# A change to a kernel

A Trainium2 kernel in raw Bass. Each change is traced through the code before it is run; then its result is given, and at the end why.

## The inputs

From the reference program:

~~~python
kernel_name = 'mk_gnn_preln_d4_gnn_r8_d1b5dc'
~~~

The reference program's inputs, by name, type and shape:

~~~text
x: float32 [384, 1024]
src: int32 [6144]
dst: int32 [6144]
edge_type_5: int32 [6144]
edge_type_8: int32 [6144]
edge_weight: float32 [6144]
L0_gnn_edge_type_weights: float32 [4]
L0_gnn_wq: float32 [1024, 1024]
L0_gnn_bq: float32 [1024]
L0_gnn_wk: float32 [1024, 1024]
L0_gnn_bk: float32 [1024]
L0_gnn_wv: float32 [1024, 1024]
L0_gnn_bv: float32 [1024]
L0_gnn_wiq: float32 [1024, 1024]
L0_gnn_biq: float32 [1024]
L0_gnn_wik: float32 [1024, 1024]
L0_gnn_bik: float32 [1024]
L0_gnn_wiv: float32 [1024, 1024]
L0_gnn_biv: float32 [1024]
L0_gnn_wo: float32 [1024, 1024]
L0_gnn_bo: float32 [1024]
L1_gnn_weight: float32 [8, 1024, 1024]
L1_gnn_root: float32 [1024, 1024]
L1_gnn_bias: float32 [1024]
L1_gnn_w_gate: float32 [2048, 1024]
L1_gnn_b_gate: float32 [1024]
L2_gnn_W_self0: float32 [1024, 1024]
L2_gnn_W_neigh0: float32 [1024, 1024]
L2_gnn_b0: float32 [1024]
L2_gnn_W_self1: float32 [1024, 1024]
L2_gnn_W_neigh1: float32 [1024, 1024]
L2_gnn_b1: float32 [1024]
L3_gnn_bias: float32 [1024]
~~~

## The kernel

This version passes the check below. Parts that the changes do not touch are left out, as marked.

~~~python
from contextlib import ExitStack
import concourse.bass as bass
from concourse import mybir
ALU = mybir.AluOpType
ACT = mybir.ActivationFunctionType
AX = mybir.AxisListType
F32 = mybir.dt.float32
F32R = mybir.dt.float32r
I32 = mybir.dt.int32
P = 128
RING = 4
EPS = 1e-5
MASKED = -1e30
def need(eng, sem, value):
    if not (isinstance(value, int) and value <= 0):
        eng.wait_ge(sem, value)
# ... lines 17 to 23 left out
def build(nc, x, src, dst, et5, et8, ew, etw, wq, bq, wk, bk, wv, bv, wiq, biq, wik, bik, wiv, biv,
          wo, bo, rel_w, root, bias1, w_gate, b_gate, w_self0, w_neigh0, b0, w_self1, w_neigh1, b1,
          bias3, out):
    N, D = x.shape
    E = src.shape[0]
    R = rel_w.shape[0]
    H = 16
    DH = D // H
    NT = N // P
    KT = D // P
    EC = E // P
    HALF = D // 2
    SCALE = float(DH) ** -0.5
# ... lines 37 to 42 left out
    with ctx:
        def sb(name, shape, dt, scope=ctx):
            return scope.enter_context(nc.sbuf_tensor(name, shape, dt))
# ... lines 46 to 51 left out
        mask = sb("mask", [P, NT, N], F32)
# ... lines 53 to 56 left out
        e_col = sb("e_col", [P, 4, EC], F32)
# ... lines 58 to 60 left out
        spare = sb("spare", [P, 2, EC], F32)
# ... lines 62 to 64 left out
        moved = sb("moved", [P, 3, EC], F32)
# ... lines 66 to 93 left out
        with ExitStack() as scope:
            acts = sb("acts", [P, 4, 2, KT, N], F32R, scope)
        with ExitStack() as scope:
            sb("places_0_2", [P, 3, 2, KT, N], F32R, scope)
            pt = [sb(f"pt_{s}", [P, 2, NT, N], F32R, scope) for s in ("hi", "lo")]
            rinv_cols = sb("rinv_cols", [P, 2, NT, P], F32, scope)
            sb("rest_of_place_3", [P, 2 * KT * N - 4 * NT * N - 2 * NT * P], F32, scope)
            v_st = sb("v_st", [P, 2, 2, NT, P], F32R, scope)
            nmax = sb("nmax", [P, 4, NT], F32, scope)
            rsum = sb("rsum", [P, 4, NT], F32, scope)
            rinv = sb("rinv", [P, 2, NT], F32, scope)
        v_rows = acts[:, 2, :, :, :].rearrange("p s k n -> p s (k n)").rearrange(
            "p s (t d) -> p s t d", t=NT)
        o_f = rows_b[:, :, :].rearrange("p r c -> p (r c)").rearrange("p (b n) -> p b n", b=H // 2)
# ... lines 108 to 111 left out
        sc = [sc_x[:, i, :, :] for i in range(2)] + [sc_more[:, i, :, :] for i in range(2)]
# ... lines 113 to 132 left out
        ps = ctx.enter_context(nc.psum_tensor("ps", [P, 8, 512], F32))
        names = """x_in edges_in etw_in bcol_in brow_in out_stored
            rows_stored mask_based tables_zeroed weights_zeroed mask_in weight_in
            ident_made order_made spare_made zeros_made ones_made mask_base_made
            key_made edge_rows edges_turned edge_cols edges_moved met_made rows_free
# ... lines 138 to 141 left out
            tile_turned weight_turned w_hi w_lo w_used out_hi out_lo
            v_cleared v_made v_turned v_hi v_lo
            scores_ready scores_read exp_ready sum_inverted
            probs_turned pt_hi pt_lo pv_done spread_made spread_read pair_made pair_hi pair_lo last_lo
# ... lines 146 to 150 left out
        S = {n: sem(n) for n in names}
# ... lines 152 to 159 left out
        T_WO = 6 * KT
# ... lines 161 to 164 left out
        T_S0 = T_GU + KT
        T_N0 = T_S0 + KT
        T_S1 = T_N0 + KT
        T_N1 = T_S1 + KT
        T_END = T_N1 + KT
# ... lines 170 to 176 stand in the diff
            return ps[:, 2 + 2 * nt + k0 // 4:2 + 2 * nt + k1 // 4, :].rearrange("p b (k n) -> p (b k) n", n=P)
        H_FIRST = (3, 7, 13, 21, 25)
        H_ALL = (4, 10, 16, 22, 25)
        KEY, REL_KEY, KEY_T, TYPE = range(4)
        def use_of_slot(g, j):
            return (g * (KT // RING) + (j // RING + 1)) * 16 + (PIECES - 1) * 16 * (T_WO // RING)
        def use_in_pieces(g, j):
            return (g * (KT // RING) + (j // RING + 1)) * 16 * PIECES
        def landed(eng, signals, c):
            for q in range(GROUP):
                need(eng, signals[q], 16 * ((c - q + GROUP - 1) // GROUP))
        def others(c):
            g = c // GROUP % (CHUNKS // GROUP)
            return slice(GROUP * P * g, GROUP * P * (g + 1)), slice(P * (GROUP - 1 - c % GROUP),
                                                                    P * (2 * GROUP - 1 - c % GROUP))
        def hold(eng):
            eng.sem_inc(S["held_vec"] if eng is nc.vector else S["held_pool"], 1)
        block = ctx.enter_context(nc.Block())
        @block.sync
        def _(sp_):
            x_rows = x.rearrange("(t p) d -> p t d", p=P)
            for nt in range(NT):
                sp_.dma_start(xres[:, nt, :], x_rows[:, nt, :]).then_inc(x_part[nt], 16)
            def key_rows(s):
                need(sp_, S["rows_free"], s - RING + 1)
                sp_.dma_start(rows_b[:, s % RING, :],
                              rows_d[s // R, s % R * CHUNKS * P:(s % R + 1) * CHUNKS * P].partition_broadcast(P))\
                   .then_inc(rows_in[s % RING], 16)
            def weight_rows(r):
                for f, row in enumerate((rows_d[0], ew)):
# ... lines 207 to 215 left out
            def load(t0, rows_of, n):
                def four(i4):
                    for s in range(RING):
                        t = t0 + i4 + s
                        if t0 >= T_ROOT + RING:
                            sp_.wait_ge(S["w_lo"], t - RING + 1)
                        elif t0 >= T_WO + RING:
                            sp_.wait_ge(S["weight_turned"], t - T_WO - RING + 1)
# ... lines 224 to 228 left out
                else:
                    with sp_.Fori(0, n) as i:
# ... lines 231 to 233 left out
            def load_in_pieces(g, of_tile, before):
                for j in range(KT):
                    before(g * KT + j)
                    need(sp_, S["tile_turned"], g * KT + j - RING + 1)
                    for b in range(PIECES):
                        sp_.dma_start(raw[j % RING][32 * b:32 * b + 32, :].rearrange("o (c f) -> o c f", c=4),
# ... lines 240 to 259 stand in the diff
                    sp_.dma_start(plane(count_d, t // 2 - 6), zeros).then_inc(S["tables_zeroed"], 16)
                if t == 2 * (R + 6):
                    sp_.dma_start(plane(weight_d, 0), zeros).then_inc(S["weights_zeroed"], 16)
            for g, w in enumerate((wq, wk, wv)):
                load_in_pieces(g, w.rearrange("(c j o) (b f) -> j b o c f", c=4, j=KT, b=PIECES), tables)
            def stage_v(o):
                d0 = DH * (o % 2)
                sp_.wait_ge(S["v_hi"], o // 2 + 1)
                sp_.wait_ge(S["v_lo"], o // 2 + 1)
                need(sp_, S["pv_done"], o - 1)
                sp_.dma_start(v_st[:, o % 2, :, :, d0:d0 + DH].bitcast(F32),
                              v_rows[:, :, :, DH * o:DH * o + DH].bitcast(F32)).then_inc(v_staged[o % 2], 16)
            for g, w in enumerate((wiq, wik, wiv)):
                load_in_pieces(g + 3, w.rearrange("(j c o) (b f) -> j b o c f", j=KT, c=4, b=PIECES), tables)
            load(T_WO, rows(wo), 1)
            landed(sp_, mask_scattered, EC)
            sp_.dma_start(mask[:, :, :], plane(mask_d, 0)).then_inc(S["mask_in"], 16)
            for o in range(H):
                stage_v(o)
            load(T_WO + RING, lambda i: wo[bass.ds((i + RING) * P, P), :], 1)
# ... lines 280 to 287 stand in the diff
            weight_rows(1)
            load(T_ROOT + RING, lambda i: root[bass.ds((i + RING) * P, P), :], 1)
            def load_relation(r):
                for k in range(KT):
# ... lines 292 to 295 left out
                    sp_.wait_ge(S["w_lo"], t - RING + 1)
# ... lines 297 to 302 left out
            sp_.dma_start(mask[:, :, :], plane(weight_d, 0)).then_inc(S["weight_in"], 16)
# ... lines 304 to 315 left out
        def _(pe):
            def turn_edges():
                pe.wait_ge(S["edge_rows"], 1)
                for f in range(4):
                    mm = pe.transpose(ps[:, 0, EC * f:EC * f + EC], e_row[:, f, :], ident[0:EC, 0:EC])
                mm.then_inc(S["edges_turned"], 1)
            def turn(y, source, f):
                need(pe, S["turn_lo"], y - 1)
                for nt in range(NT):
                    mm = pe.transpose(ps[:, 6 + y % 2, P * nt:P * nt + P],
                                      source[:, nt, P * f:P * f + P], ident[:, :])
                mm.then_inc(S["turned"], 1)
            def turn_weight(g, j):
                pe.wait_ge(raw_in[j % RING], use_of_slot(g, j))
                if j >= 2:
                    pe.wait_ge(S["w_lo"], g * KT + (j - 1))
                for k in range(KT):
                    mm = pe.transpose(ps[:, 4 - 2 * (j % 2) + k // 4, P * (k % 4):P * (k % 4) + P],
                                      raw[j % RING][:, P * k:P * k + P], ident[:, :])
                mm.then_inc(S["weight_turned"], 1)
            def column_tile(g, j, a, ready=None):
                pe.wait_ge(S["w_lo"], g * KT + (j + 1))
                i = 0
                for k in range(KT):
                    if ready:
                        ready(k)
                    for stationary, moving in ((whi, 0), (whi, 1), (wlo, 0)):
                        mm = pe.matmul(ps[:, j % 2, 0:N], stationary[j % RING][:, k, :],
                                       acts[:, a, moving, k, :], start=i == 0, stop=i == 3 * KT - 1)
                        i += 1
                mm.then_inc(S["w_used"], 1)
            pe.wait_ge(S["ident_made"], 2)
            for n, (nt, k0, k1) in enumerate(START):
# ... lines 349 to 351 left out
                for k in range(k0, k1):
                    mm = pe.transpose(ps[:, 2 + 2 * nt + k // 4, P * (k % 4):P * (k % 4) + P],
                                      h0[:, nt, P * k:P * k + P], ident[:, :])
                mm.then_inc(S["start_turned"], 1)
            pe.wait_ge(S["bcol_in"], 16 * 7)
# ... lines 357 to 377 stand in the diff
                        pe.wait_ge(S["v_made"], j - 1)
# ... lines 379 to 409 stand in the diff
                    mm = pe.transpose(ps[:, 4 + (o * NT + m) % 2, P * nt:P * nt + P],
                                      sc[o % 4][:, nt, P * m:P * m + P], ident[:, :])
                mm.then_inc(S["probs_turned"], 1)
            def spread_sums(pair):
                pe.wait_ge(S["sum_inverted"], 2 * pair + 2)
# ... lines 415 to 418 left out
                for nt in range(NT):
                    mm = pe.transpose(ps[:, 7, P * nt:P * nt + P], rinv_cols[:, pair % 2, nt, :], ident[:, :])
                mm.then_inc(S["spread_made"], 1)
            def weigh_values(o):
# ... lines 423 to 425 left out
                elif e == 0:
# ... lines 427 to 430 left out
                n = 0
                for m in range(NT):
                    for a, c in ((0, 0), (0, 1), (1, 0)):
                        mm = pe.matmul(ps[:, 6, 0:N], v_st[:, e, a, m, :], pt[c][:, o % 2, m, :],
# ... lines 435 to 444 stand in the diff
                turn_probs(e, 1)
                if o + 1 < H:
                    scores(pair + 1, 0)
                    scores(pair + 1, 1)
# ... lines 449 to 453 left out
                if o + 1 < H:
                    scores(pair + 1, 2)
                turn_probs(o, 1)
                turn_probs(o, 2)
# ... lines 458 to 467 stand in the diff
                for nt in range(NT):
                    mm = pe.transpose(ps[:, 6 + j % 2, P * nt:P * nt + P],
                                      y_t[:, j % 2, P * nt:P * nt + P], ident[:, :])
                mm.then_inc(S["y_turned"], 1)
            for j in range(KT):
                if j + 2 < KT:
                    turn_weight(6, j + 2)
                need(pe, S["y_evacuated"], j - 1)
                column_tile(6, j, 0, None if j else pair_ready)
# ... lines 477 to 479 left out
            def row_tile(t, slot, stationary, k, nt, first=False, last=False):
                for a, weight in ((0, whi_row), (0, wlo_row), (1, whi_row)):
                    for f in range(2):
                        mm = pe.matmul(ps[:, 2 * nt + f, :], stationary[a][:, k, P * nt:P * nt + P],
                                       weight[slot][:, HALF * f:HALF * f + HALF],
                                       start=first and a == 0 and weight is whi_row,
                                       stop=last and a == 1, skip_group_check=True)
                return mm
            def row_block(t, slot, stationary, k, first=False, bank_free=None):
                pe.wait_ge(S["w_lo"], t + 1)
                for nt in range(NT):
                    if bank_free:
                        bank_free(nt)
                    mm = row_tile(t, slot, stationary, k, nt, first)
                mm.then_inc(S["w_used"], 1)
            def last_two_blocks(t, one, two, two_ready):
                pe.wait_ge(S["w_lo"], t + 2)
# ... lines 497 to 499 left out
                for nt in range(NT):
                    if nt == NT - 1:
                        mm = row_tile(t, (KT - 2) % RING, *one, nt)
                        mm.then_inc(S["w_used"], 1)
                    mm = row_tile(t + 1, (KT - 1) % RING, *two, nt, last=True)
                    mm.then_inc(S["sum_ready" if nt < NT - 1 else "w_used"], 1)
            def start_relation(q, edges, ready, a6):
                a6()
                ready()
                for s in range(NT):
                    mm = pe.matmul(ps[:, 6, 0:N], ones_r[:, :], edges[:, s, :], start=s == 0, stop=s == NT - 1)
                mm.then_inc(S["agg_ready"], 1)
                sum_edges(q, edges, 0)
            def sum_edges(q, edges, k):
# ... lines 514 to 516 left out
                for s in range(NT):
                    for a in range(2):
                        mm = pe.matmul(ps[:, 7 - k % 2, 0:N], h_row[a][:, s, P * k:P * k + P],
                                       edges[:, s, :], start=i == 0, stop=i == 2 * NT - 1)
                        i += 1
                mm.then_inc(S["agg_ready"], 1)
# ... lines 523 to 527 left out
            def own_product(t0, y0, source, q, edges, ready, first_free=None):
                for k in range(KT):
                    if k == 2:
                        pe.wait_ge(S["h_ready"], H_ALL[max(q - R + 1, 0) + 1])
                    if k == KT - 1:
                        pe.wait_ge(S["row_lo"], (q - R + 1) * NT + NT if q >= R else NT)
                        start_relation(q, edges, ready, lambda: pe.wait_ge(S["turn_lo"], y0 + KT))
# ... lines 535 to 598 left out
            for nt in range(NT):
                i = 0
                for k in range(NT):
                    for a, w in ((0, 0), (0, 1), (1, 0)):
                        mm = pe.matmul(ps[:, nt, 0:N], h_t[a][:, k, P * nt:P * nt + P], w3[w][:, k, :],
                                       start=i == 0, stop=i == 3 * NT - 1)
                        i += 1
                mm.then_inc(S["out_psum"], 1)
        @block.scalar
        def _(act):
# ... lines 609 to 613 left out
            def norm_std(n, nt):
                act.wait_ge(S["var_ready"], NT * n + nt + 1)
                act.activation(std[:, nt, :], mv[:, nt, 1:2], ACT.Sqrt, bias=epsc[:, 0:1]).then_inc(S["std_ready"], 1)
            def norm_relu(n, nt, target, parts):
                act.wait_ge(S["shift_ready"], NT * n + nt + 1)
                for part in parts:
                    act.activation(target[:, nt, part], xres[:, nt, part], ACT.Relu, bias=shift[:, nt, :],
                                   scale=rstd[:, nt, :]).then_inc(S["h_ready"], 1)
# ... lines 622 to 637 left out
            def norm_relu_0(nt, k0, k1):
                act.wait_ge(S["shift_ready"], nt + 1)
                act.activation(h0[:, nt, :].rearrange("p (f b i) -> p b f i", f=KT, b=4)[:, :, k0:k1],
                               xres[:, nt, :].rearrange("p (b f i) -> p b f i", f=KT, b=4)[:, :, k0:k1],
                               ACT.Relu, bias=shift[:, nt, :], scale=rstd[:, nt, :]).then_inc(S["h_ready"], 1)
            def start_high(n):
                nt, k0, k1 = START[n]
                act.wait_ge(S["start_turned"], n + 1)
                act.activation(acts[:, 0, 0, k0:k1, P * nt:P * nt + P], start_block(nt, k0, k1), ACT.Copy)\
                   .then_inc(S["start_hi"], 1)
            HALVES = [slice(0, HALF), slice(HALF, D)]
            def tile_high(g, j):
                act.wait_ge(S["tile_turned"], g * KT + (j + 1))
                act.wait_ge(S["w_used"], g * KT + (j + 1))
                act.activation(whi[j % RING][:, :, :].rearrange("p f (c o) -> p f c o", c=4), wt_tiles[j % 2],
                               ACT.Copy).then_inc(S["w_hi"], 1)
# ... lines 654 to 668 left out
            norm_relu_0(*START[0])
            norm_std(0, 1)
            norm_relu_0(*START[1])
            start_high(0)
            norm_std(0, 2)
            norm_relu_0(*START[2])
            norm_relu_0(*START[3])
            tile_high(0, 0)
# ... lines 677 to 687 stand in the diff
            act.wait_ge(S["bcol_made"], 2)
            def eight_tiles(g, a):
                for j in range(KT):
                    tile_high(g, j + 2)
                    act.wait_ge(S["w_used"], g * KT + (j + 1 + W_CREDIT))
                    act.activation(acts[:, a, 0, j, :], ps[:, j % 2, 0:N], ACT.Identity,
                                   bias=bcol[:, bass.ds(g * KT + j, 1)]).then_inc(S["out_hi"], 1)
            def v_high(j):
                act.wait_ge(S["v_turned"], j + 1)
# ... lines 697 to 705 stand in the diff
                    if KT - 3 <= j < KT - 1:
                        column_high(g + 1, j + 3 - KT)
                    act.wait_ge(S["w_used"], g * KT + (j + 1 + W_CREDIT))
                    need(act, S["v_turned"], j - 1)
                    act.activation(v_f[:, j % 2, :], ps[:, j % 2, 0:N], ACT.Identity,
# ... lines 711 to 726 stand in the diff
                act.activation(pt[0][:, o % 2, m, :], ps[:, 4 + (o * NT + m) % 2, 0:N], ACT.Copy)\
                   .then_inc(S["pt_hi"], 1)
            def read_spread(pair):
                act.wait_ge(S["spread_made"], pair + 1)
                act.activation(o_f[:, pair, :], ps[:, 7, 0:N], ACT.Copy).then_inc(S["spread_read"], 1)
            def pair_high(pair):
# ... lines 733 to 741 stand in the diff
                probs_high(e, 0)
                probs_high(e, 1)
                if more:
                    exp(e + 2, 0)
                    exp(o + 2, 0)
                    exp(e + 2, 1)
                probs_high(e, 2)
                probs_high(o, 0)
                if more:
                    exp(o + 2, 1)
                probs_high(o, 1)
                probs_high(o, 2)
                if more:
                    exp(e + 2, 2)
                    exp(o + 2, 2)
# ... lines 757 to 759 left out
            act.wait_ge(S["probs_turned"], H * NT)
            act.dma_start(xres[:, :, :], x.rearrange("(t p) d -> p t d", p=P)).then_inc(S["x_in"], 16)
            pair_high(H // 2 - 1)
            act.activation(unread[:, 1:2], epsc[:, :], ACT.Sqrt)
            for j in range(KT):
                if j + 2 < KT:
                    column_high(6, j + 2)
                else:
                    row_high_at(T_WO + j + 2)
                act.wait_ge(S["w_used"], T_WO + j + 1 + W_CREDIT)
                need(act, S["y_turned"], j - 1)
                act.activation(y_t[:, j % 2, :], ps[:, j % 2, 0:N], ACT.Identity,
                               bias=bcol[:, T_WO + j:T_WO + j + 1]).then_inc(S["y_evacuated"], 1)
# ... lines 773 to 837 left out
            act.activation(w3[0][:, :, :], mask[:, :, :], ACT.Copy).then_inc(S["w3_hi"], 1)
# ... lines 839 to 844 left out
        def _(dve):
            link = Chain(dve, S["vec_chain"])
# ... lines 847 to 886 left out
            dve.scalar_tensor_tensor(e_row[:, REL_KEY, :], e_in[:, 2, :], float(N * N), e_row[:, KEY, :],
                                     ALU.mult, ALU.add).then_inc(S["edge_rows"], 1)
            dve.wait_ge(S["etw_in"], 16)
            link(dve.tensor_scalar(sp[:, 0, :], etw_b[:, :], 0.0, None, ALU.max))
            link(dve.tensor_scalar(sp[:, 1, :], etw_b[:, :], -1.0, None, ALU.mult))
            dve.tensor_tensor(sp[:, 2, :], etw_b[:, :], sp[:, 1, :], ALU.max).then_inc(S["sp_max"], 1)
            def meet(n):
                s, j = divmod(n, CHUNKS)
                f, c = divmod(n, EC)
                if j == 0:
                    dve.wait_ge(rows_in[s % RING], 16 * (s // RING + 1))
                need(dve, S["met_made"], n - 1)
                cols, later = others(c)
                dve.scalar_tensor_tensor(same[:, n % 2, :], rows_b[:, s % RING, cols],
                                         e_col[:, KEY + f, c:c + 1], order[:, later], ALU.is_equal, ALU.mult,
                                         accum_out=met[:, f, c:c + 1]).then_inc(S["met_made"], 1)
                if j == CHUNKS - 1:
                    dve.wait_ge(S["met_made"], n + 1)
                    dve.sem_inc(S["rows_free"], 1)
            def turned_low(y, target, hi):
                dve.wait_ge(S["turn_hi"], y + 1)
                dve.tensor_tensor(target, ps[:, 6 + y % 2, 0:N], hi.bitcast(F32), ALU.subtract).then_inc(S["turn_lo"], 1)
            def turn_tile(g, j):
                need(dve, S["w_lo"], g * KT + (j - 1))
                dve.wait_ge(raw_in[j % RING], use_in_pieces(g, j))
                dve.transpose(wt[j % 2], raw[j % RING][:, :]).then_inc(S["tile_turned"], 1)
            def tile_low(g, j):
                dve.wait_ge(S["w_hi"], g * KT + (j + 1))
                dve.tensor_tensor(wlo[j % RING][:, :, :].rearrange("p f (c o) -> p f c o", c=4), wt_tiles[j % 2],
                                  whi[j % RING][:, :, :].bitcast(F32).rearrange("p f (c o) -> p f c o", c=4),
                                  ALU.subtract).then_inc(S["w_lo"], 1)
            def column_low(g, j):
                dve.wait_ge(S["w_hi"], g * KT + (j + 1))
                b = 4 - 2 * (j % 2)
                dve.tensor_tensor(wlo[j % RING][:, :, :],
                                  ps[:, b:b + 2, :].rearrange("p b (k n) -> p (b k) n", n=P),
                                  whi[j % RING][:, :, :].bitcast(F32), ALU.subtract).then_inc(S["w_lo"], 1)
            def start_low(n):
                nt, k0, k1 = START[n]
                dve.wait_ge(S["start_hi"], n + 1)
                dve.tensor_tensor(acts[:, 0, 1, k0:k1, P * nt:P * nt + P], start_block(nt, k0, k1),
                                  acts[:, 0, 0, k0:k1, P * nt:P * nt + P].bitcast(F32), ALU.subtract)\
                   .then_inc(S["start_lo"], 1)
# ... lines 930 to 945 stand in the diff
            dve.wait_ge(S["ident_made"], 2)
            dve.wait_ge(S["mask_base_made"], 1)
            dve.wait_ge(S["sp_made"], 1)
            for nt in range(NT):
                block_of = mask[:, nt, P * nt:P * nt + P]
                dve.scalar_tensor_tensor(block_of, ident[:, :], sp[:, 5, 3:4], block_of, ALU.mult, ALU.add)\
# ... lines 952 to 954 left out
            def row_low(t, slot):
                dve.wait_ge(S["w_hi"], t + 1)
                dve.tensor_tensor(wlo_row[slot], raw[slot][:, :], whi_row[slot].bitcast(F32), ALU.subtract)\
                   .then_inc(S["w_lo"], 1)
            def eight_tiles(g, a):
                for j in range(KT):
                    turn_tile(g, j + 3)
                    tile_low(g, j + 2)
                    for n in range(2):
                        meet(2 * (g * KT + j) + n)
                    dve.wait_ge(S["out_hi"], g * KT + (j + 1))
                    dve.scalar_tensor_tensor(acts[:, a, 1, j, :], ps[:, j % 2, 0:N], bcol[:, bass.ds(g * KT + j, 1)],
                                             acts[:, a, 0, j, :].bitcast(F32), ALU.add, ALU.subtract)\
                       .then_inc(S["out_lo"], 1)
            def v_low(j):
                dve.wait_ge(S["v_hi"], j + 1)
# ... lines 971 to 992 stand in the diff
                hold(dve)
                dve.tensor_tensor_reduce(sc[o % 4][:, nt, :], ps[:, 2 * (nt % 2) + o % 2, 0:N], mask[:, nt, :],
                                         -SCALE, 3e38, ALU.add, ALU.min, nmax[:, o % 4, nt:nt + 1])\
                   .then_inc(S["scores_read"], 1)
            def invert_sums(o):
                d0 = DH * (o % 2)
                dve.wait_ge(S["exp_ready"], 6 * (o // 2) + 5 + o % 2)
# ... lines 1000 to 1005 stand in the diff
                                  pt[0][:, o % 2, m, :].bitcast(F32), ALU.subtract).then_inc(S["pt_lo"], 1)
            def make_pair(pair):
                dve.wait_ge(S["spread_read"], pair + 1)
# ... lines 1009 to 1019 stand in the diff
                e, o = 2 * pair, 2 * pair + 1
                more = o + 1 < H
                if more:
                    score_max(e + 2, 0)
                    score_max(o + 2, 0)
                    score_max(e + 2, 1)
                probs_low(e, 0)
                probs_low(e, 1)
                if more:
                    score_max(o + 2, 1)
# ... lines 1030 to 1033 left out
                if more:
                    score_max(e + 2, 2)
                probs_low(o, 1)
                if more:
                    score_max(o + 2, 2)
                probs_low(o, 2)
# ... lines 1040 to 1049 stand in the diff
                                  ps[:, 6 + j % 2, 0:N].rearrange("p (t n) -> p t n", t=NT), ALU.add)\
                   .then_inc(S["y_added"], 1)
            dve.wait_ge(S["x_in"], 16)
            for j in range(KT):
                if j + 2 < KT:
                    column_low(6, j + 2)
                else:
                    row_low(T_WO + j + 2, (j + 2) % RING)
# ... lines 1058 to 1064 left out
            def read_sums(q, k):
                dve.wait_ge(S["agg_ready"], q * (KT + 1) + (k + 2))
                need(dve, S["mean_lo"], q * KT + k)
                dve.tensor_tensor(mean_f[:, k % 2, :], ps[:, 7 - k % 2, 0:N], inv[:, :], ALU.mult)\
                   .then_inc(S["agg_read"], 1)
            def read_counts(q):
# ... lines 1071 to 1073 left out
                dve.reciprocal(inv[:, :], cnt[:, :]).then_inc(S["inv_made"], 1)
# ... lines 1075 to 1082 left out
            def sum_weights(r, i, j):
# ... lines 1084 to 1090 left out
                dve.scalar_tensor_tensor(same[:, j % 2, :], rows_b[:, 2 * i, cols], e_col[:, KEY, col],
                                         rows_b[:, 2 * i + 1, cols], ALU.is_equal, ALU.mult,
                                         accum_out=weight_sum[:, col]).then_inc(S["weight_sums"], 1)
# ... lines 1094 to 1174 left out
            def summed(nt, meanwhile):
                sum_of(3, T_END - 1, nt)
                for f in range(2):
                    half = slice(HALF * f, HALF * f + HALF)
                    dve.tensor_tensor(xres[:, nt, half], xres[:, nt, half], ps[:, 2 * nt + f, :], ALU.add)\
# ... lines 1180 to 1188 left out
            for nt in range(NT):
                dve.wait_ge(S["out_psum"], nt + 1)
                dve.wait_ge(S["out_based"], nt + 1)
                dve.tensor_tensor(u[:, nt, 0:N], u[:, nt, 0:N], ps[:, nt, 0:N], ALU.add).then_inc(S["out_done"], 1)
        @block.gpsimd
        def _(pool):
            link = Chain(pool, S["pool_chain"])
# ... lines 1196 to 1205 left out
            for i in range(2):
                link(pool.iota(spare_i[:, i, :], pattern=[[0, EC // GROUP], [P, GROUP]],
                               base=(1, R)[i] * N * N, channel_multiplier=1))
            link(pool.tensor_copy(spare[:, :, :], spare_i[:, :, :]))
            link(pool.memset(mask[:, :, :], MASKED / SCALE))
            pool.affine_select(out=mask[:, :, :], in_=mask[:, :, :], compare_op=ALU.not_equal, fill=0.0, base=0,
                               pattern=[[-P, NT], [1, N]], channel_multiplier=-1).then_inc(S["mask_base_made"], 1)
            for g, b in enumerate((bq, bk, bv, biq, bik, biv, bo)):
                pool.dma_start(b_in[KT * g:KT * g + KT, :].rearrange("j (c o) -> j c o", c=4) if g < 3
# ... lines 1215 to 1227 stand in the diff
                link(pool.tensor_scalar(edge_val[:, :], e_col[:, TYPE, :], float(t), sp[:, 5, t - 1:t],
                                        ALU.is_equal, ALU.mult))
                link(pool.tensor_tensor(type_val[:, :], type_val[:, :], edge_val[:, :], ALU.add))
            def cells(i, f, piece):
                cs = slice(piece * CHUNKS, (piece + 1) * CHUNKS)
                pool.wait_ge(S["met_made"], f * EC + (piece + 1) * CHUNKS)
                link(pool.tensor_scalar(picked[:, i, :], met[:, f, cs], LATER, None, ALU.is_lt))
                link(pool.tensor_tensor(picked[:, i, :], picked[:, i, :], moved[:, i, cs], ALU.mult))
                link(pool.tensor_tensor(picked[:, i, :], picked[:, i, :], spare[:, i % 2, cs], ALU.add))
                link(pool.tensor_copy(cell[:, i, cs], picked[:, i, :]))
# ... lines 1238 to 1244 left out
            def add_counts(c):
# ... lines 1246 to 1251 left out
                pool.indirect_dma_start(count_d, bass.IndirectOffsetOnAxis(ap=cell[:, 1, c:c + 1], axis=0),
                                        met[:, 1, c:c + 1], None, compute_op=ALU.add)\
                    .then_inc(counts_added[c % GROUP], 16)
            for o in range(2):
                d0 = DH * (1 - o)
                pool.memset(v_st[:, o, :, :, d0:d0 + DH].bitcast(F32), 0.0).then_inc(S["v_cleared"], 1)
# ... lines 1258 to 1261 left out
            def pair_low(pair):
                pool.wait_ge(S["pair_hi"], pair + 1)
                pool.tensor_tensor(acts[:, 0, 1, pair, :], o_f[:, pair, :], acts[:, 0, 0, pair, :].bitcast(F32),
                                   ALU.subtract).then_inc(S["pair_lo"], 1)
# ... lines 1266 to 1274 left out
            def mean_low(q, k):
                pool.wait_ge(S["mean_hi"], q * KT + (k + 1))
                pool.tensor_tensor(mean[1][:, k % 2, :], mean_f[:, k % 2, :], mean[0][:, k % 2, :].bitcast(F32),
                                   ALU.subtract).then_inc(S["mean_lo"], 1)
            def count_in(r, nt):
# ... lines 1280 to 1284 left out
                pool.tensor_tensor(total_r[:, nt, :], total_r[:, nt, :].bitcast(F32),
                                   rel_r[:, r % 2, nt, :].bitcast(F32), ALU.add).then_inc(S["total_made"], 1)
# ... lines 1287 to 1311 left out
            for nt in range(NT):
# ... lines 1313 to 1315 left out
                pool.tensor_tensor(xres[:, nt, :], xres[:, nt, :], h[:, nt, :], ALU.add).then_inc(S["gate_sum"], 1)
# ... lines 1317 to 1321 left out
            for nt in range(NT):
                pool.tensor_tensor(xres[:, nt, :], xres[:, nt, :], brow[:, :], ALU.add).then_inc(S["x_based"], 1)
# ... lines 1324 to 1326 left out
            for nt in range(NT):
                pool.wait_ge(S["x_done"], 2 * nt + 2)
                pool.tensor_tensor(u[:, nt, :], xres[:, nt, :], brow[:, :], ALU.add).then_inc(S["out_based"], 1)
# ... lines 1330 to 1351 left out
~~~

## The check

Each version is built for the chip and then run in the instruction-level simulator with its race detector on. The run must end, and the outputs must be finite and agree with the reference within bounds. A version can fail by a data race, a semaphore race, a deadlock, NaN or inf, wrong values, a read of memory that it has not written, or a refusal by the build. The simulator fills memory that was never written with NaN and refuses most reads of bytes that still belong to an earlier tile.

## Change 1, to the kernel above

~~~diff
--- before.py
+++ after.py
@@ -170,7 +170,7 @@
         W_CREDIT = RING
         O_CREDIT = 2
         S_CREDIT = 2
-        PAIR_AFTER = (19, 21, 25, 27, 31, 33, 37)
+        PAIR_AFTER = (17, 19, 21, 25, 27, 29)
         Y_H1, Y_U, Y_H2, Y_MID, Y_H3 = (KT * n for n in range(5))
         START = ((0, 0, KT), (1, 0, KT), (2, 0, KT // 2), (2, KT // 2, KT))
         def start_block(nt, k0, k1):
@@ -240,20 +240,20 @@
                                       of_tile[j, b]).then_inc(raw_in[j % RING], 16)
             zeros = total_r[:, :, :].bitcast(F32)
             def tables(t):
-                if t == 1:
+                if t == RING:
                     sp_.wait_ge(S["edge_rows"], 1)
                     sp_.dma_start(rows_d.rearrange("f (c p) -> c f p", p=P), e_row[:, KEY:REL_KEY + 1, :])\
                        .then_inc(S["rows_stored"], 16)
-                if t == 2:
                     sp_.wait_ge(S["rows_stored"], 16)
                     key_rows(0)
+                if t == 5:
                     key_rows(1)
-                if t == 4:
                     key_rows(2)
-                    key_rows(3)
                     sp_.wait_ge(S["mask_base_made"], 1 + NT)
                     sp_.dma_start(plane(mask_d, 0), mask[:, :, :]).then_inc(S["mask_based"], 16)
                     sp_.wait_ge(S["zeros_made"], 1)
+                if t == 7:
+                    key_rows(3)
                 if t % 3 == 2 and RING <= t // 3 + 1 < 2 * R:
                     key_rows(t // 3 + 1)
                 if t % 2 == 0 and 6 <= t // 2 < R + 6:
@@ -280,8 +280,8 @@
             load(T_ROOT, rows(root), 1)
             landed(sp_, counts_added, EC)
             sp_.wait_ge(S["probs_turned"], H * NT)
-            sp_.wait_ge(S["pair_lo"], H // 2 - 1)
-            sp_.wait_ge(S["last_lo"], 1)
+            sp_.wait_ge(S["pair_lo"], H // 2 - 2)
+            sp_.wait_ge(S["last_lo"], 2)
             relation_counts(0)
             relation_counts(1)
             weight_rows(0)
@@ -357,21 +357,48 @@
             pe.wait_ge(S["start_lo"], 1)
             pe.transpose(ps[:, 2, 0:7 * KT], b_in[:, :], ident[0:7 * KT, 0:7 * KT]).then_inc(S["bcol_made"], 1)
             pe.wait_ge(S["edge_cols"], 1)
-            pe.wait_ge(S["start_lo"], len(START))
-            def eight_tiles(g, a):
-                for j in range(KT):
+            def turned_at(k):
+                n = 1 + min(n for n, (nt, k0, k1) in enumerate(START) if nt == NT - 1 and k < k1)
+                if k == 0 or n > 1 + min(n for n, (nt, k0, k1) in enumerate(START) if nt == NT - 1 and k - 1 < k1):
+                    pe.wait_ge(S["start_lo"], n)
+            def eight_tiles(g, a, first=0, ready=None):
+                for j in range(first, KT):
                     pe.wait_ge(S["out_lo"], g * KT + (j - 1 + O_CREDIT))
-                    column_tile(g, j, a)
+                    column_tile(g, j, a, ready if j == 0 else None)
             def turn_v(j):
                 pe.wait_ge(S["v_made"], j + 1)
                 need(pe, S["v_lo"], j - 1)
                 for m in range(NT):
                     mm = pe.transpose(ps[:, 6 + j % 2, P * m:P * m + P], v_f[:, j % 2, P * m:P * m + P], ident[:, :])
                 mm.then_inc(S["v_turned"], 1)
+            def score_bank(pair, nt):
+                return (2 * (nt % 2) if pair else 4 - 2 * (nt % 2))
+            def scores(pair, nt):
+                if pair > 1 or pair and nt:
+                    pe.wait_ge(S["scores_read"], 6 * pair + (0, -2, 2)[nt])
+                elif pair:
+                    pe.wait_ge(S["v_made"], KT)
+                elif nt < 2:
+                    pe.wait_ge(S["w_lo"], T_WO + 1 + nt)
+                else:
+                    pe.wait_ge(S["scores_read"], 2)
+                for n, (a, c) in enumerate(((0, 0), (0, 1), (1, 0))):
+                    for e in range(2):
+                        d = slice(DH * e, DH * e + DH)
+                        mm = pe.matmul(ps[:, score_bank(pair, nt) + e, 0:N],
+                                       acts[d, 0, a, pair, P * nt:P * nt + P],
+                                       acts[d, 1, c, pair, :], start=n == 0, stop=n == 2)
+                        if n == 2:
+                            mm.then_inc(S["scores_ready"], 1)
             def value_tiles(g):
                 for j in range(KT):
                     if KT - 3 <= j < KT - 1:
                         turn_weight(g + 1, j + 3 - KT)
+                    if j == KT - 2:
+                        scores(0, 0)
+                    if j == KT - 1:
+                        scores(0, 1)
+                        scores(0, 2)
                     if j < 2:
                         pe.wait_ge(S["out_lo"], g * KT + (j - 1 + O_CREDIT))
                     else:
@@ -379,31 +406,16 @@
                     column_tile(g, j, 3)
                     if j:
                         turn_v(j - 1)
-            with pe.Fori(0, 3) as g:
+            eight_tiles(0, 0, ready=turned_at)
+            with pe.Fori(1, 3) as g:
                 eight_tiles(g, 0)
             with pe.Fori(3, 5) as g:
                 eight_tiles(g, g - 2)
             value_tiles(5)
-            def scores(pair, nt):
-                if pair:
-                    pe.wait_ge(S["scores_read"], 6 * pair + (0, -2, 2)[nt])
-                elif nt == 0:
-                    pe.wait_ge(S["v_made"], KT)
-                elif nt == 1:
-                    pe.wait_ge(S["w_lo"], T_WO + 2)
-                else:
-                    pe.wait_ge(S["scores_read"], 2)
-                for n, (a, c) in enumerate(((0, 0), (0, 1), (1, 0))):
-                    for e in range(2):
-                        d = slice(DH * e, DH * e + DH)
-                        mm = pe.matmul(ps[:, 2 * (nt % 2) + e, 0:N], acts[d, 0, a, pair, P * nt:P * nt + P],
-                                       acts[d, 1, c, pair, :], start=n == 0, stop=n == 2)
-                        if n == 2:
-                            mm.then_inc(S["scores_ready"], 1)
             def turn_probs(o, m):
                 pe.wait_ge(S["exp_ready"], 6 * (o // 2) + 5 + o % 2)
                 if o == 0 and m < 2:
-                    pe.wait_ge(S["w_lo"], T_WO + 1)
+                    pe.wait_ge(S["scores_read"], 6)
                 else:
                     pe.wait_ge(S["pt_lo"], o * NT + m - 1)
                 for nt in range(NT):
@@ -435,10 +447,7 @@
                                        start=e == 0 and n == 0, stop=e == 1 and n == 3 * NT - 1, skip_group_check=True)
                         n += 1
                 mm.then_inc(S["pv_done"], 1)
-            scores(0, 0)
-            scores(0, 1)
             turn_v(KT - 1)
-            scores(0, 2)
             for pair in range(H // 2):
                 e, o = 2 * pair, 2 * pair + 1
                 turn_probs(e, 0)
@@ -458,10 +467,10 @@
                 weigh_values(e)
             weigh_values(H - 1)
             pe.wait_ge(S["scores_read"], H * NT)
-            pe.wait_ge(S["pair_lo"], KT - 1)
+            pe.wait_ge(S["pair_lo"], KT - 2)
             def pair_ready(k):
-                if k == KT - 1:
-                    pe.wait_ge(S["last_lo"], 1)
+                if k >= KT - 2:
+                    pe.wait_ge(S["last_lo"], k - (KT - 3))
             def turn_y(j):
                 pe.wait_ge(S["y_evacuated"], j + 1)
                 need(pe, S["y_added"], j - 1)
@@ -677,11 +686,11 @@
             start_high(1)
             start_high(2)
             start_high(3)
+            tile_high(0, 1)
             act.wait_ge(S["sp_max"], 1)
             act.activation(sp[:, 3, :], sp[:, 2, :], ACT.Exp, scale=-1.0).then_inc(S["sp_exp"], 1)
             act.wait_ge(S["sp_exp"], 1)
             act.activation(sp[:, 4, :], sp[:, 3, :], ACT.Ln, bias=1.0).then_inc(S["sp_ln"], 1)
-            tile_high(0, 1)
             act.activation(ones_r[:, :], same[:, 0, 0:P], ACT.Copy).then_inc(S["ones_made"], 1)
             act.wait_ge(S["bcol_made"], 1)
             act.activation(bcol[:, :], ps[:, 2, 0:7 * KT], ACT.Copy).then_inc(S["bcol_made"], 1)
@@ -697,9 +706,14 @@
                 act.activation(v_rows[:, 0, :, P * j:P * j + P],
                                ps[:, 6 + j % 2, 0:N].rearrange("p (t d) -> p t d", t=NT), ACT.Copy)\
                    .then_inc(S["v_hi"], 1)
+            def exp(o, nt):
+                act.wait_ge(S["scores_read"], 6 * (o // 2) + 2 * nt + o % 2 + 1)
+                act.activation(sc[o % 4][:, nt, :], sc[o % 4][:, nt, :], ACT.Exp, scale=-1.0,
+                               bias=nmax[:, o % 4, nt:nt + 1],
+                               accum_out=rsum[:, o % 4, nt:nt + 1]).then_inc(S["exp_ready"], 1)
             def value_tiles(g):
                 for j in range(KT):
-                    if j == KT - 1:
+                    if j == KT - 2:
                         act.activation(unread[:, 0:1], epsc[:, :], ACT.Exp)
                     if j + 2 < KT:
                         tile_high(g, j + 2)
@@ -711,16 +725,15 @@
                                    bias=bcol[:, g * KT + j:g * KT + j + 1]).then_inc(S["v_made"], 1)
                     if j:
                         v_high(j - 1)
+                    if j == KT - 2:
+                        for nt in range(NT):
+                            exp(0, nt)
+                            exp(1, nt)
             with act.Fori(0, 3) as g:
                 eight_tiles(g, g + 1)
             with act.Fori(3, 5) as g:
                 eight_tiles(g, g - 3)
             value_tiles(5)
-            def exp(o, nt):
-                act.wait_ge(S["scores_read"], 6 * (o // 2) + 2 * nt + o % 2 + 1)
-                act.activation(sc[o % 4][:, nt, :], sc[o % 4][:, nt, :], ACT.Exp, scale=-1.0,
-                               bias=nmax[:, o % 4, nt:nt + 1],
-                               accum_out=rsum[:, o % 4, nt:nt + 1]).then_inc(S["exp_ready"], 1)
             def probs_high(o, m):
                 need(act, S["pv_done"], o - 1)
                 act.wait_ge(S["probs_turned"], o * NT + (m + 1))
@@ -733,9 +746,6 @@
                 act.wait_ge(S["pair_made"], pair + 1)
                 act.activation(acts[:, 0, 0, pair, :], o_f[:, pair, :], ACT.Copy).then_inc(S["pair_hi"], 1)
             v_high(KT - 1)
-            for nt in range(NT):
-                exp(0, nt)
-                exp(1, nt)
             for pair in range(H // 2):
                 e, o = 2 * pair, 2 * pair + 1
                 more = o + 1 < H
@@ -930,16 +940,17 @@
             dve.wait_ge(S["h_ready"], 1)
             turn_tile(0, 0)
             start_low(0)
-            start_low(1)
             dve.wait_ge(S["edges_turned"], 1)
             dve.tensor_copy(e_col[:, :, :], ps[:, 0, 0:4 * EC].rearrange("p (f c) -> p f c", f=4))\
                .then_inc(S["edge_cols"], 1)
+            start_low(1)
             start_low(2)
             start_low(3)
             dve.wait_ge(S["h_ready"], len(START))
             turn_tile(0, 1)
+            dve.wait_ge(S["w_lo"], 1)
+            tile_low(0, 1)
             turn_tile(0, 2)
-            tile_low(0, 1)
             dve.wait_ge(S["sp_ln"], 1)
             link(dve.tensor_tensor(sp[:, 5, :], sp[:, 0, :], sp[:, 4, :], ALU.add))
             dve.tensor_scalar(sp[:, 5, :], sp[:, 5, :], 1.0 / SCALE, None, ALU.mult).then_inc(S["sp_made"], 1)
@@ -971,22 +982,6 @@
                 dve.tensor_tensor(v_rows[:, 1, :, P * j:P * j + P],
                                   ps[:, 6 + j % 2, 0:N].rearrange("p (t d) -> p t d", t=NT),
                                   v_rows[:, 0, :, P * j:P * j + P].bitcast(F32), ALU.subtract).then_inc(S["v_lo"], 1)
-            def value_tiles(g):
-                for j in range(KT):
-                    if j + 3 < KT:
-                        turn_tile(g, j + 3)
-                    if j + 2 < KT:
-                        tile_low(g, j + 2)
-                    if KT - 3 <= j < KT - 1:
-                        column_low(g + 1, j + 3 - KT)
-                    for n in range(2):
-                        meet(2 * (g * KT + j) + n)
-                    if j:
-                        v_low(j - 1)
-            for g in range(5):
-                eight_tiles(g, g + 1 if g < 3 else g - 3)
-            value_tiles(5)
-            dve.wait_ge(S["mask_in"], 16)
             def score_max(o, nt):
                 dve.wait_ge(S["scores_ready"], 6 * (o // 2) + 2 * nt + o % 2 + 1)
                 need(dve, S["probs_turned"], (o - 3) * NT)
@@ -1000,6 +995,27 @@
                 link(dve.reciprocal(rinv[:, o % 2, :], rsum[:, o % 4, :]))
                 dve.tensor_copy(rinv_cols[:, o // 2 % 2, :, d0:d0 + DH],
                                 rinv[:, o % 2, :].unsqueeze(2).to_broadcast([P, NT, DH])).then_inc(S["sum_inverted"], 1)
+            def value_tiles(g):
+                for j in range(KT):
+                    if j + 3 < KT:
+                        turn_tile(g, j + 3)
+                    if j + 2 < KT:
+                        tile_low(g, j + 2)
+                    if KT - 3 <= j < KT - 1:
+                        column_low(g + 1, j + 3 - KT)
+                    for n in range(2):
+                        meet(2 * (g * KT + j) + n)
+                    if j:
+                        v_low(j - 1)
+                    if j == KT - 3:
+                        dve.wait_ge(S["mask_in"], 16)
+                    if j == KT - 2:
+                        for nt in range(NT):
+                            score_max(0, nt)
+                            score_max(1, nt)
+            for g in range(5):
+                eight_tiles(g, g + 1 if g < 3 else g - 3)
+            value_tiles(5)
             def probs_low(o, m):
                 dve.wait_ge(S["pt_hi"], o * NT + (m + 1))
                 dve.tensor_tensor(pt[1][:, o % 2, m, :], ps[:, 4 + (o * NT + m) % 2, 0:N],
@@ -1009,11 +1025,7 @@
                 dve.wait_ge(S["pv_done"], 2 * pair + 2)
                 dve.tensor_tensor(o_f[:, pair, :], ps[:, 6, 0:N], o_f[:, pair, :], ALU.mult)\
                    .then_inc(S["pair_made"], 1)
-            for nt in range(NT):
-                score_max(0, nt)
-                if nt == 1:
-                    v_low(KT - 1)
-                score_max(1, nt)
+            v_low(KT - 1)
             invert_sums(0)
             invert_sums(1)
             for pair in range(H // 2):
@@ -1040,10 +1052,13 @@
                 if more:
                     invert_sums(e + 2)
                     invert_sums(o + 2)
+            def last_pair_low(pair):
+                dve.wait_ge(S["pair_hi"], pair + 1)
+                dve.tensor_tensor(acts[:, 0, 1, pair, :], o_f[:, pair, :],
+                                  acts[:, 0, 0, pair, :].bitcast(F32), ALU.subtract).then_inc(S["last_lo"], 1)
+            last_pair_low(H // 2 - 2)
             make_pair(H // 2 - 1)
-            dve.wait_ge(S["pair_hi"], H // 2)
-            dve.tensor_tensor(acts[:, 0, 1, H // 2 - 1, :], o_f[:, H // 2 - 1, :],
-                              acts[:, 0, 0, H // 2 - 1, :].bitcast(F32), ALU.subtract).then_inc(S["last_lo"], 1)
+            last_pair_low(H // 2 - 1)
             def add_y(j):
                 dve.wait_ge(S["y_turned"], j + 1)
                 dve.tensor_tensor(xres[:, :, P * j:P * j + P], xres[:, :, P * j:P * j + P],
@@ -1215,13 +1230,13 @@
                               else b_in[KT * g:KT * g + KT, :],
                               b.rearrange("(c j o) -> j c o", c=4, j=KT) if g < 3
                               else b.rearrange("(j p) -> j p", p=P)).then_inc(S["bcol_in"], 16)
-            pool.wait_ge(S["edge_cols"], 1)
-            for i, (f, of) in enumerate(((KEY, 0), (REL_KEY, 1), (KEY_T, 0))):
-                link(pool.tensor_tensor(moved[:, i, :], e_col[:, f, :], spare[:, of, :], ALU.subtract))
             pool.wait_ge(S["w_hi"], 1)
             pool.tensor_tensor(wlo[0][:, :, :].rearrange("p f (c o) -> p f c o", c=4), wt_tiles[0],
                                whi[0][:, :, :].bitcast(F32).rearrange("p f (c o) -> p f c o", c=4),
                                ALU.subtract).then_inc(S["w_lo"], 1)
+            pool.wait_ge(S["edge_cols"], 1)
+            for i, (f, of) in enumerate(((KEY, 0), (REL_KEY, 1), (KEY_T, 0))):
+                link(pool.tensor_tensor(moved[:, i, :], e_col[:, f, :], spare[:, of, :], ALU.subtract))
             pool.wait_ge(S["sp_made"], 1)
             link(pool.tensor_scalar(type_val[:, :], e_col[:, TYPE, :], 0.0, sp[:, 5, 3:4], ALU.is_equal, ALU.mult))
             for t in range(1, 5):
~~~

### Trace

1. The hunks in order.
 - `PAIR_AFTER` goes from 7 entries to 6: (17, 19, 21, 25, 27, 29). Its reader is in lines left out.
 - sync `tables`: `rows_d` store moves from t=1 to t=4, with `key_rows(0)`; rows 1, 2 and the mask store at t=5; row 3 at t=7.
 - sync waits: `pair_lo` ≥ 6, `last_lo` ≥ 2.
 - PE: `start_lo` wait split through `turned_at`; `scores` placed before `value_tiles`, with `score_bank`; pair 0 scores run inside `value_tiles`; `turn_probs` waits `scores_read` ≥ 6.
 - PE tail: `pair_lo` ≥ 6, `last_lo` 1 then 2.
 - ACT: `tile_high(0, 1)` earlier; `exp` for pair 0 inside `value_tiles` at j=KT-2.
 - DVE: `start_low(1)` after `edge_cols`; a `w_lo` wait before `tile_low(0, 1)`; `score_max` for pair 0 at j=KT-2; `last_pair_low` for pairs 6 and 7.
 - Pool: `wlo[0]` subtraction ahead of `moved`.

2. Constants. H=16 and H//2=8 pairs. `bcol` for 7*KT tiles, `o_f` with b=H//2 viewed alongside KT columns of `acts`, and `2 * nt + k0 // 4` fit KT=8, D=1024, DH=64, NT=3, N=384. T_WO=48.

3. Pair handoff. Does `pair_lo` reach 6? Pool's `pair_low` loop is left out, but PAIR_AFTER went from 7 to 6 entries, which fits pairs 0..5. DVE makes pairs 6 and 7, `last_lo` 1 and 2. PE's `pair_ready`: k=6 waits 6-5=1, k=7 waits 2. Sync waits 6 and 2. DVE's `last_pair_low(6)` waits `pair_hi` ≥ 7, and ACT's `pair_high(6)` needs `pair_made` 7, which DVE's loop must give before its end; that call sits in the left-out lines, as it did when Pool took pair 6. ACT ends with `pair_high(7)`, so pair 6 is earlier. `make_pair(7)` follows `last_pair_low(6)`: ACT's `pair_high(6)` does not need `pair_made` 8. Closed.

4. Sync tables. What does `t` count? `load_in_pieces` calls `before(g*KT + j)`, so t runs 0..47. At t=4 sync waits `edge_rows`, then `rows_stored`. Tile j=4 also waits `tile_turned` ≥ 1. `edge_rows` depends on DVE before the tiles. At t=5 it waits `mask_base_made` ≥ 4: DVE's three diagonal ops need `sp_made`, after `turn_tile(0, 2)`, whose raw tile 2 was issued at t=2. `meet(0)` needs row 0, issued at t=4, and DVE's `eight_tiles` j=0 first does `turn_tile(0, 3)`, issued at t=3. Row 3 at t=7: `key_rows(3)` needs `rows_free` ≥ 0, none. The `rows_in[3]` order: the `t % 3 == 2` branch starts at s=4 when t//3+1=4, t=11. So slots stay in order. Row s is needed at meet 8s or so; CHUNKS meets per row, with EC=E/128. `meet` n goes up to 96 over 48 tiles, 2R rows with R=8 gives 16 rows, CHUNKS=6, EC=48?. The row 3 meets start at n=18, that is tile 9, whose `turn_tile` of tile 12 is issued at t=12, after t=7. Row 1 at n=6, tile 3: issued t=5. Does t=5 wait on work that needs later tiles? Tile 5 waits on `tile_turned` ≥ 2 only after `before`. No cycle.

5. The zeros wait and `t == 6..`: `zeros_made` is waited at t=5, before the first `tables_zeroed` store at t=12. The order holds.

6. PE `turned_at`. START index 2 covers nt=2, k<4, index 3 k<8. k=0: n=3; k=1..3: the same, no wait; k=4: n=4 > 3, waits 4. `start_lo` 3 covers nt 0 and 1 fully and nt 2's k 0..3. But `column_tile` writes ps banks 0 and 1, with start blocks in banks 2..7: no clash. `edge_cols` read bank 0 is waited. bcol's `ps[:, 2]` is ACT's to read and PE's next writer to bank 2 is far off.
 The `bcol_made` transpose into bank 2 waits `start_lo` ≥ 1, which frees block nt=0 in banks 2 and 3. Same as before.

7. `eight_tiles(0, 0, ready=turned_at)`: `ready if j == 0`. Inside the Fori, `ready` is None. `pe.wait_ge(S["out_lo"], g*KT+j+1)` with g=0 needs 1+j... `j - 1 + O_CREDIT` = j+1, so `out_lo` carries initial credit, as before. Fine.

8. DVE start. `start_low(1)` now follows the edge copy; `edges_turned` is raised on PE, its call being in left-out lines 349-351. If `turn_edges` stands inside the START loop after block n=1 and waits `edge_rows`, DVE made that earlier. PE's START transposes do not wait on `start_lo`. No cycle.
 `dve.wait_ge(S["w_lo"], 1)` before `tile_low(0, 1)`: Pool's `wlo[0]` gives 1 and DVE gives 2, so the counting semaphore is ordered. Pool waits `w_hi` ≥ 1 (ACT `tile_high(0, 0)`), then subtracts `wt[0]`. `turn_tile(0, 2)` overwrites `wt[0]` after need `w_lo` ≥ 1. Old order had the same wait there. ACT `tile_high(0, 1)` needs `tile_turned` 2, given by `turn_tile(0, 1)` prior; `w_used` ≥ 2 with the W credit of 4. DVE `tile_low(0, 1)` waits `w_hi` 2. Good. Pool's earlier work waits for `mask_base_made` etc., no dependency on DVE.

9. ACT `sp_max`: DVE made it early. ACT `tile_high(0, 1)` before the Exp depends only on DVE `turn_tile(0, 1)`, which waits `h_ready` 4, done by ACT earlier. `sp_ln` is waited by DVE after `tile_low(0, 1)`. No cycle.

10. Score banks for pair 0: nt=0 → 4,5; nt=1 → 2,3; nt=2 → 4,5. Who else uses 2..5 in `value_tiles`? `turn_weight(6, 0)` at j=5 writes banks 4,5; `turn_weight(6, 1)` at j=6 writes banks 2,3. At j=6 PE runs `turn_weight(6, 1)`, then `scores(0, 0)` waiting `w_lo` ≥ 49 = `column_low(6, 0)`, which frees 4,5. At j=7, `scores(0, 1)` waits 50, freeing 2,3. `scores(0, 2)` waits `scores_read` ≥ 2, freeing 4,5. DVE's reader is `ps[:, 2 * (nt % 2) + o % 2, 0:N]` in `score_max`, shown at line 985 as unchanged context?

11. That question decides. The hunk at 971-992 shows `def score_max(o, nt):` with `scores_ready` and `probs_turned` waits; line 984 `hold(dve)` and 985 `tensor_tensor_reduce(sc[...], ps[:, 2 * (nt % 2) + o % 2, 0:N], ...)` are untouched by any hunk, since old lines 983-992 end at the `hold` line and the next hunk begins at 1000. 

12. Correction on line numbers: that hunk's old side covers 971 to 992 and ends on the `need(dve, S["probs_turned"], ...)` line; `hold(dve)` is 993 and the reduce is 994. The next hunk's old side starts at 1000. So the reduce is unchanged and still reads `2 * (nt % 2) + o % 2`: banks 0, 1 for nt=0, banks 2, 3 for nt=1, banks 0, 1 for nt=2. For pair 0 the scores stand in 4, 5 / 2, 3 / 4, 5. Only nt=1 matches. For pair 1 onward both sides use `2 * (nt % 2)` and match.

13. What are banks 0 and 1 doing at that time? `column_tile` writes `ps[:, j % 2, 0:N]`.
 - Bank 0: `column_tile(5, 6)` follows `scores(0, 0)` on PE. DVE reaches `score_max(0, 0)` after `v_low(5)`, which needs `v_hi` 6, so ACT's `v_high(5)`, so `turn_v(5)`, issued after `column_tile(5, 6)`. The Trainium skill says matmuls complete in program order, so that write is over. ACT's copy of bank 0 to `v_f` precedes `v_high(5)` too. The read is ordered, but takes value-projection sums as scores.
 - Bank 1, nt=0: `column_tile(5, 7)` follows `scores(0, 2)`, which waits `scores_read` ≥ 2, so `score_max(1, 0)` is over. Ordered.
 - Bank 1, nt=2: `score_max(1, 2)` waits only for `scores_ready` ≥ 6, given by the last matmul of `scores(0, 2)`. PE's next work is `column_tile(5, 7)`, writing bank 1, with `w_lo` 48 long met (`scores(0, 0)` needed 49). PE's wait just above is on `v_made`, raised by ACT for earlier j; nothing in it concerns `scores_read` 6. DVE has no wait on `w_used` or `v_made` in between. Nothing orders that read with that write.

14. The skill's PSUM page lists exactly this pairing, a TensorE write with a VectorE read of one bank and quadrant, as a collision. Twenty-four matmuls of k×3 keep bank 1 busy while DVE goes through `score_max(0, 1)` to `(1, 2)`, so an actual overlap is likely as well.

15. Other new accesses, briefly. ACT's `exp` at j=6 waits `scores_read` up to 6, all from DVE at j=6, needing PE `scores(0, 2)` at j=7; PE there needs `w_lo` 50, given by `column_low(6, 1)` before, and no ACT step after its exps. No cycle. The mask write is covered by `mask_in`, whose load needs the scatter work in left-out lines.

16. Forecast: the bank renaming for pair 0 reached the writer and not the reader. Two results follow: unordered access to bank 1 between `score_max(1, 2)` and `column_tile(5, 7)`, and pair 0's softmax fed with value sums. The race is met during the run, before outputs are compared, so it ranks first; wrong values come second.

Verdict before the run: it fails with a data race (chance of passing: 4 in 100).

### Result

The version failed with a data race.

~~~text
PsumBankConflict: PSUM bank conflict (core 0): DVE READ(ps) and the earlier PE WRITE(ps) both use PSUM bank 1, partitions 0-31, and nothing orders them: the earlier instruction is PE instruction #1213 and engine DVE is only synchronized with PE instructions through #1209.
Prior Instruction I-2038 :  PE Matmult out=[dt.float32@ps_set+512:[[4096, 128], [1, 384]]] in=[dt.float32r@acts_set+18816:[[24576, 128], [1, 384]], dt.float32r@whi3_set+128:[[1024, 128], [1, 128]]] start_tensor_calc=False stop_tensor_calc=False tile_size=(128, 128) tile_position=(0, 0) 
Current Instruction I-7384 : DVE TENSOR_TENSOR_REDUCE_ADD_MIN out=[dt.float32@xres_set+1920:[[3072, 128], [1, 384]], dt.float32@nmax_set+5:[[12, 128], [1, 1]]] in=[dt.float32@ps_set+512:[[4096, 128], [1, 384]], dt.float32@mask_set+768:[[1152, 128], [1, 384]], 300000000000000000000000000000000000000, -0.125] isa_opcode=174 verify=True op_name=TENSOR_TENSOR_REDUCE_ADD_MIN rd1_en=True subdim=0 shape=CustomDveShape.TTSS imm2=0.0 row=1 perf_max=0 stateful=False 
~~~

## Trying a fix

Steps 12 and 13 found it. `nmax_set+5` and `mask_set+768` identify DVE's read as `score_max(1, 2)`; PE #1213 is `column_tile(5, 7)` writing bank 1, beyond DVE's #1209. The reader must follow `score_bank`: pair 0 uses 4/5, 2/3, 4/5. No other printed score reader touches `ps`.

~~~diff
--- before.py
+++ after.py
@@ -987,5 +987,6 @@
                 need(dve, S["probs_turned"], (o - 3) * NT)
                 hold(dve)
-                dve.tensor_tensor_reduce(sc[o % 4][:, nt, :], ps[:, 2 * (nt % 2) + o % 2, 0:N], mask[:, nt, :],
+                bank = (2 * (nt % 2) if o > 1 else 4 - 2 * (nt % 2)) + o % 2
+                dve.tensor_tensor_reduce(sc[o % 4][:, nt, :], ps[:, bank, 0:N], mask[:, nt, :],
                                          -SCALE, 3e38, ALU.add, ALU.min, nmax[:, o % 4, nt:nt + 1])\
                    .then_inc(S["scores_read"], 1)
~~~

Pair 0 is now read where PE wrote it, away from `column_tile` in banks 0 and 1. Reuse of banks 4 and 5 waits for `scores_read` 2, then 6; `scores(1, 1)` waits for 4 before banks 2 and 3. `v_low(7)` still keeps `invert_sums(0)` after the last value tile. No count or space changes. The remaining risk is a later fault hidden by this one, likely around the moved pair 6 handoff in left-out lines. Chance of passing: 87 in 100.

The patched version passed the check.

The pass confirms that the reader's banks were the fault. The patch cures it and gives up nothing of the change: pair 0's scores still run inside `value_tiles`, with no wait added. It repeats `score_bank`'s arithmetic in `score_max`, so the two must be kept in step. The first try's forecast guessed at left-out lines for a later fault around pair 6, and none appeared. The patched version was not run on a chip.

## Why change 1 failed

The rule is the message's and the Trainium skill's PSUM page's: accesses by two engines to one bank and quadrant must be ordered. Before the change the same read was safe, since the scores came after `value_tiles` and `scores(0, 0)` waited for `v_made` ≥ KT.

A chip would be harmed: the page gives error 1004 and wrong data for such an overlap, and even without overlap the scores read for nt=0 and nt=2 are value sums.

The trace in hindsight. The forecast was right. Step 12 decided it, and step 13 named the very pair. Step 11 is false in "end at the `hold` line" and in its line numbers 984 and 985 (step 10 has 985 too): that hunk's old side ends on the `probs_turned` line, and `hold(dve)` is 993 and the reduce 994, as step 12 corrects. Step 10 is also false in "freeing 4,5" for `scores(0, 2)`: in the failing version the two reads that `scores_read` ≥ 2 counts are of banks 0 and 1, as step 12 shows. Step 4 is false in "meet 8s or so": `key_rows` comes every three tiles with two meets each, so 6s, as its own next figures use. Step 8 is false in "waits for `mask_base_made`": Pool's `affine_select` raises that semaphore. Steps 3, 7, 8 and 15 lean on left-out lines: the `pair_low` loop, the initial credits, the START loop and Pool's earlier work, the mask scatter; the pass of the patched version, with those hunks unchanged, settles them for the simulator. Step 16's second fault, softmax fed with value sums, was not run to a comparison; the patched version does not have it.

To carry over. When a change moves one engine's PSUM output to other banks for some iterations, check that the reader on the other engine computes the same bank index for those iterations, and what the old bank holds by then.
